# A change to a kernel

A Trainium2 kernel in raw Bass. Each change is traced through the code before it is run; then its result is given, and at the end why.

## The inputs

From the reference program:

~~~python
kernel_name = 'mk_gps_d1_gnn_r8_a1f707'
~~~

The reference program's inputs, by name, type and shape:

~~~text
x: float32 [1250, 512]
src: int32 [40000]
dst: int32 [40000]
edge_attr_20: float32 [40000, 20]
edge_attr_3: float32 [40000, 3]
edge_weight: float32 [40000]
L0_gnn_W_in2f_s: float32 [128, 128]
L0_gnn_W_in2f_v: float32 [128, 128]
L0_gnn_Wf1: float32 [20, 128]
L0_gnn_bf1: float32 [128]
L0_gnn_Wf2: float32 [128, 768]
L0_gnn_bf2: float32 [768]
L0_gnn_W1_s: float32 [256, 128]
L0_gnn_W1_v: float32 [256, 128]
L0_gnn_W2_s: float32 [128, 128]
L0_gnn_W2_v: float32 [128, 128]
L0_mix_Wq: float32 [512, 512]
L0_mix_bq: float32 [512]
L0_mix_Wk: float32 [512, 512]
L0_mix_bk: float32 [512]
L0_mix_Wv: float32 [512, 512]
L0_mix_bv: float32 [512]
L0_mix_Wo: float32 [512, 512]
L0_mix_bo: float32 [512]
L0_mix_gamma: float32 [512]
L0_mix_beta: float32 [512]
L0_ffn_router_w: float32 [8, 512]
L0_ffn_w_gate: float32 [8, 512, 1024]
L0_ffn_w_up: float32 [8, 512, 1024]
L0_ffn_w_down: float32 [8, 1024, 512]
~~~

## The kernel

This version passes the check below. Parts that the changes do not touch are left out, as marked.

~~~python
from contextlib import ExitStack
import concourse.bass as bass
from concourse import mybir
import numpy as np
F32 = mybir.dt.float32
BF16 = mybir.dt.bfloat16
I32 = mybir.dt.int32
U32 = mybir.dt.uint32
ALU = mybir.AluOpType
ACT = mybir.ActivationFunctionType
AX = mybir.AxisListType
P = 128
N, D = 1250, 512
NC_, CR = 10, 125
DJ = D // P
# ... lines 16 to 25 left out
GC = FG * QC
NF = -(-NQ // FG)
W = 32
NG = -(-N // P)
TS = P // W
NB = NG * TS
# ... lines 32 to 35 left out
NS = 4 * TS
# ... lines 37 to 39 left out
SCOLS = -(-SMAX // P)
# ... lines 41 to 43 left out
R = 20
# ... lines 45 to 48 left out
GR = 16
GT = P // GR
ZG = -(-(NB + 1) * GT // P)
# ... lines 52 to 54 left out
EX, HID = 8, 1024
# ... lines 56 to 63 left out
COLS = [(0, 500), (500, 500), (1000, 250)]
BIG = 3.0e38
C_ID, C_TRI, C_IOTA = 0, P, 2 * P
C_REV = C_IOTA + NB
C_ONE = C_REV + EX
C_TILE = C_ONE + P
NKEEP = C_TILE + SCOLS
# ... lines 71 to 78 left out
def constants():
# ... lines 80 to 90 left out
    for d in range(ZI):
# ... lines 92 to 95 left out
        own = p % GT if d < ZG else p % GR
# ... lines 97 to 103 left out
class Chain:
    def __init__(self, eng, sem):
        self.eng, self.sem, self.n = eng, sem, 0
    def __call__(self, ins):
        self.n += 1
        ins.then_inc(self.sem, 1)
        self.eng.wait_ge(self.sem, self.n)
def gps_layer(nc, t, out):
    ctx = ExitStack()
    with ctx:
        def sb(name, shape, dt=F32):
            return ctx.enter_context(nc.sbuf_tensor(name, shape, dt))
        def sem(name):
            return ctx.enter_context(nc.semaphore(name))
# ... lines 118 to 122 left out
        psum = ctx.enter_context(nc.psum_tensor("psum", [P, 8 * 512], F32))
        bank = [psum[:, i * 512:(i + 1) * 512] for i in range(8)]
        const = sb("const", [P, NKEEP])
        ident = const[:, C_ID:C_ID + P]
        xrow = sb("xrow", [P, NC_, D])
        stats = sb("stats", [P, NC_, 6])
        mv = sb("mv", [P, NC_, 2])
        rstd = sb("rstd", [P, NC_])
        small = sb("small", [P, 4])
        st_group = sb("st_group", [1, SCOLS * P], I32)
# ... lines 133 to 138 stand in the diff
        bias = sb("bias", [P, D])
        wf2 = sb("wf2", [P, D])
        w_in = sb("w_in", [P, 2, P])
        w1 = sb("w1", [P, 4, P])
        w2 = sb("w2", [P, 2, P])
        routw = sb("routw", [P, DJ, EX])
        passed = sem("passed")
        def wait_alone(eng, s, value):
            eng.wait_ge(s, value)
            eng.sem_inc(passed, 1)
# ... lines 149 to 154 left out
        with ExitStack() as inner:
            def sbi(name, shape, dt=F32):
                return inner.enter_context(nc.sbuf_tensor(name, shape, dt))
# ... lines 158 to 169 left out
            place = sbi("place", [P, EK], I32)
            tri_b, sel_b, col_b = sbi("tri_b", [P, P], BF16), sbi("sel_b", [P, NB], BF16), sbi("col_b", [P, P + NB - 1], BF16)
            cnt_i, nt, off, end = sbi("edges_i", [P, 1], I32), sbi("nt", [P, 1]), sbi("off", [P, 1]), sbi("end", [P, 1])
            diag = sbi("diag", [P // 2, 3, NB])
            picked = sbi("picked", [P, ZI, NB])
# ... lines 175 to 180 stand in the diff
            spread = sbi("spread", [P, TS, NG])
            tb = sbi("tb", [P, TS + 1, SCOLS])
# ... lines 183 to 185 left out
            rsq, rn, rc = sbi("rsq", [P, GC, 3]), sbi("rn", [P, 2, GC]), sbi("rc", [P, GC])
# ... lines 187 to 201 left out
            qT = spare[:, 0:DJ * N].rearrange("p (m n) -> p m n", m=DJ)
            ke = spare[:, DJ * N:DJ * N + 2 * D].rearrange("p (a d) -> p a d", a=2)
            kt_ = sbi("kt_", [P, 2, D])
            kvb = sbi("kvb", [P, DJ, P + 2])
            zeros = xT[:].rearrange("p m n -> p (m n)")[:, 0:GR * RECW]
            qe, tab, y, ao = ke, ke, ks, kt_
            aoT = vs[:].rearrange("p a g d -> p (a g d)")[:, 0:2 * DJ * CR].rearrange("p (a j n) -> p a j n", a=2, j=DJ)
            member_s, cast_s, col_mm, counted, tile_mm, based, diag_s, row_mm = (sem(n_) for n_ in (
                "member_done", "constants_cast", "counts_mm", "tiles_counted", "tile_starts_mm", "bases_done", "diagonals", "rows_mm"))
# ... lines 211 to 225 stand in the diff
            k_mm, v_mm, k_biased, v_rows, k_exp, ks_rows, kv_mm, kvb_s = (sem(n_) for n_ in (
# ... lines 227 to 234 stand in the diff
            PB, TQ = (bank[0], bank[1], bank[2], bank[4]), bank[3]
            TAB = (bank[0], bank[1], bank[2], bank[4], bank[5])
            RING = len(PB)
            POS_AT = {u: range((u - 1) * 4, u * 4) for u in range(1, 11)}
# ... lines 239 to 250 stand in the diff
            PROJ_END = max(PROJ_AT) + 1
            KEYS_IN, ZEROS_OUT, QUERIES_IN = 6, 8, 16
            assert PROJ_END <= NQ
            with nc.Block() as block:
                @block.sync
                def _(sp):
# ... lines 257 to 260 left out
                    sp.dma_start(to_i[:, 0:EF], main("src")).then_inc(load_s, 16)
                    sp.wait_ge(cleared, 1)
                    sp.dma_start(to_i[:ELAST, EF:EK], last("src")).then_inc(load_s, 16)
                    sp.dma_start(sconst[:], t["consts"][:, NKEEP:]).then_inc(load_c, 16)
                    sp.dma_start(const[:], t["consts"][:, 0:NKEEP]).then_inc(load_c, 16)
# ... lines 266 to 349 left out
                def _(pe):
                    def quad(u):
# ... lines 352 to 356 left out
                        if u >= 2:
                            pe.wait_ge(x_read, u - 1)
                        nc.tensor.matmul(HP[u % 2][:, 0:k_ * P // W], fT[:k_, g % 2, u % FG, :], wf1[:k_, 0:k_ * P // W], start=True, stop=True).then_inc(quad_mm, 1)
                    def turn_edges(g):
                        pe.wait_ge(one_done, g + 1)
                        if g >= 1:
                            pe.wait_ge(f_done, g)
# ... lines 364 to 366 left out
                        ins.then_inc(raw_turned, 1)
                    def position(n_, b, c0, c1):
                        if n_ >= RING:
                            pe.wait_ge(pos_read, n_ - RING + 1)
                        nc.tensor.matmul(PB[n_ % RING][:, 0:c1 - c0], tri_b[:], member[:, b, c0:c1], start=True, stop=False)
                        nc.tensor.matmul(PB[n_ % RING][:, 0:c1 - c0], sel_b[:, b:b + 1].to_broadcast([P, P]), base[:, c0:c1],
                                         start=False, stop=True).then_inc(pos_mm, 1)
                    def turn_x(c):
# ... lines 375 to 381 stand in the diff
                            src = xn[:CR, c, 0:P] if j == 0 else xn[:CR, c, P + j - 1:D:3]
                            ins = nc.tensor.transpose(bank[c % 2][:, j * CR:(j + 1) * CR], src, const[:CR, C_ID:C_ID + CR])
                        ins.then_inc(pe_s, 1)
                    def table_rows(c):
                        pe.wait_ge(turned_copied, c + 1)
                        if c == 0:
                            pe.wait_ge(load_w, 16 * 2)
                        if c >= 1:
                            pe.wait_ge(table_copied, c)
# ... lines 391 to 393 left out
                        ins.then_inc(table_mm, 1)
# ... lines 395 to 400 stand in the diff
                            ins = nc.tensor.matmul(bank[c % 2][:CR, :], xT[:, j, c * CR:(c + 1) * CR], wk[:, j, :],
                                                   start=(j == 0), stop=(j == DJ - 1))
                        ins.then_inc(k_mm, 1)
                    def values(c):
                        if c == 0:
                            pe.wait_ge(table_copied, NC_)
# ... lines 407 to 412 left out
                    def kv_sums(c):
                        pe.wait_ge(v_rows, c + 1)
                        pe.wait_ge(ks_rows, c + 1)
                        for g in range(DJ):
                            ins = nc.tensor.matmul(bank[4 + g // 2][:, (g % 2) * 256:(g % 2) * 256 + P + 1], ks[:CR, c % 2, g * P:(g + 1) * P],
                                                   vs[:CR, c % 2, g, 0:P + 1], start=(c == 0 and g % 2 == 0), stop=(c == NC_ - 1),
                                                   skip_group_check=True)
                        ins.then_inc(kv_mm, 1)
                    def queries(i):
                        m, n0, nn = QS[i]
# ... lines 423 to 466 left out
                    nc.tensor.matmul(bank[MM][:, 320:321], sconst[:, C_TRI2 - NKEEP:C_TRI2 - NKEEP + P], nt[:], start=True, stop=True).then_inc(tile_mm, 1)
                    pe.wait_ge(diag_s, 1)
                    nc.tensor.matmul(bank[MM][:, 328:328 + 3 * NB], const[:P // 2, C_ONE:C_ONE + P], diag[:].rearrange("p a b -> p (a b)"),
                                     start=True, stop=True).then_inc(row_mm, 1)
# ... lines 471 to 475 left out
                    for u in range(NQ):
                        if u:
                            quad(u)
                        if u % FG == 2 and u // FG + 1 < NF:
# ... lines 480 to 488 stand in the diff
                            ins.then_inc(tabs_mm, 1)
                        if u in TURN_AT:
                            turn_x(TURN_AT[u])
                        if u - 1 in TURN_AT:
                            table_rows(TURN_AT[u - 1])
                        if u in K_AT:
                            keys(K_AT[u])
                        if u in V_AT:
# ... lines 497 to 507 left out
                        if u - 1 in PROJ_AT:
# ... lines 509 to 518 stand in the diff
                        if g >= 2:
                            act.wait_ge(quad_mm, (g - 1) * FG)
                        n_ = min(FG, NQ - g * FG)
                        if g == NF - 1:
                            nc.scalar.copy(fT[:W, g % 2, n_ - 1, :], TQ[:W, (n_ - 1) * P:n_ * P])
                            n_ -= 1
                        nc.scalar.copy(fT[:, g % 2, 0:n_, :], TQ[:, 0:n_ * P].rearrange("p (i e) -> p i e", e=P)).then_inc(f_done, 1)
                    def softplus(u):
                        n_ = P * min(QC, EK - u * QC)
                        x, l = HP[u % 2][:, 0:n_], soft[:, u % 2, 0:n_]
                        act.wait_ge(quad_mm, u + 1)
                        if u >= 2:
# ... lines 531 to 540 stand in the diff
                        if c == 0:
                            act.wait_ge(zeroed, 16 * ZI)
                            act.wait_ge(zeros_out, 16 * (NBLK - MINBLK))
                        nc.scalar.copy(xT[:, :, c * CR:(c + 1) * CR],
                                       bank[c % 2][:, 0:DJ * CR].rearrange("p (j n) -> p j n", j=DJ)).then_inc(turned_copied, 1)
                    def copy_table(c):
# ... lines 547 to 549 left out
                        nc.scalar.mul(tab[:CR, c % 2, :], bank[2][:CR, :], float(P) ** -0.5).then_inc(table_copied, 1)
                    def key_exp(c):
                        act.wait_ge(k_biased, c + 1)
                        if c < 2:
# ... lines 554 to 561 stand in the diff
                        act.wait_ge(q_biased, i + 1)
                        if i < 2:
                            act.wait_ge(ks_rows, NC_)
# ... lines 565 to 572 stand in the diff
                        if c >= 2:
                            act.wait_ge(p_mm, c - 1)
                        if c == 0:
                            act.wait_ge(kv_mm, NC_)
                        nc.scalar.copy(aoT[:, c % 2, :, :], bank[2][:, 0:DJ * CR].rearrange("p (j n) -> p j n", j=DJ)).then_inc(o_turned, 1)
# ... lines 578 to 585 stand in the diff
                    nc.scalar.copy(col_b[:], sconst[:, C_COL - NKEEP:C_COL - NKEEP + P + NB - 1])
                    nc.scalar.copy(tri_b[:], const[:, C_TRI:C_TRI + P])
                    nc.scalar.copy(sel_b[:], sconst[:, C_SEL - NKEEP:C_SEL - NKEEP + NB]).then_inc(cast_s, 1)
                    lengths(0)
                    copy_edges(0)
                    for u in range(NQ + 1):
# ... lines 592 to 594 left out
                            lengths(u // FG + 1)
                        if u % FG == 2 and u // FG + 1 < NF:
# ... lines 597 to 604 stand in the diff
                        if u - 1 in TURN_AT:
                            copy_table(TURN_AT[u - 1])
                        if u in K_AT:
                            key_exp(K_AT[u])
# ... lines 609 to 615 left out
                def _(dve):
                    link = Chain(dve, chain)
                    def weights_a(g):
# ... lines 619 to 621 left out
                        nc.vector.memset(r[:, 0:n_, RONE], 1.0).then_inc(one_done, 1)
# ... lines 623 to 636 left out
                    def equal(u):
                        iota = const[:, C_IOTA:C_IOTA + W].unsqueeze(1)
# ... lines 639 to 643 left out
                    def record(u):
# ... lines 645 to 649 left out
                        dve.wait_ge(eq_done, u + 1)
                        if u % FG == 0:
                            dve.wait_ge(cc_done, u // FG + 1)
                        nc.vector.tensor_tensor(r[:, :, RO:RDST].rearrange("p j (v w) -> p j v w", v=4),
                                                eq[:, u % 2, 0:n_].unsqueeze(2).to_broadcast([P, n_, 4, W]),
                                                cc[:, u // FG % 2, u % FG * QC:u % FG * QC + n_, :].unsqueeze(3).to_broadcast([P, n_, 4, W]), ALU.mult).then_inc(hot_done, 1)
                        dve.wait_ge(quad_ln, u + 1)
                        nc.vector.scalar_tensor_tensor(r[:, :, 0:P], HP[u % 2][:, 0:n_ * P].rearrange("p (j f) -> p j f", j=n_), 0.0,
                                                       soft[:, u % 2, 0:n_ * P].rearrange("p (j f) -> p j f", j=n_),
                                                       ALU.max, ALU.add).then_inc(x_read, 1)
                    def position(n_, b, c0, c1):
                        dve.wait_ge(pos_mm, n_ + 1)
                        if n_ >= 2:
# ... lines 663 to 673 stand in the diff
                        link(nc.vector.tensor_scalar(passes[:], cnt_i[0:1, 0:1], (NS // TS).bit_length() - 1, None, ALU.arith_shift_right))
                        link(nc.vector.tensor_tensor(tile1[:], ng, first[:].unsqueeze(2).to_broadcast([P, NG, TS]), ALU.add))
                        link(nc.vector.tensor_scalar(tile0[:].rearrange("p g j -> p (g j)"), nrow[:, 1, :], 1.0 / P, None, ALU.mult))
                        link(nc.vector.tensor_tensor(tile0[:], tile0[:], first[:].unsqueeze(2).to_broadcast([P, NG, TS]), ALU.subtract))
                        for j in range(SCOLS):
                            s = const[:, C_TILE + j:C_TILE + j + 1].to_broadcast([P, NG])
# ... lines 680 to 719 left out
                    def query_bias(i):
                        m, n0, nn = QS[i]
                        dve.wait_ge(q_mm, i + 1)
                        nc.vector.tensor_scalar(qT[:, m, n0:n0 + nn], bank[i % 2][:, 0:nn], bq[:, m:m + 1], None, ALU.add).then_inc(q_biased, 1)
                    def query_rows(i):
                        m, n0, nn = QS[i]
# ... lines 726 to 814 left out
                    for u in range(NQ + 1):
# ... lines 816 to 825 left out
                        if u - 1 in POS_AT and u not in POS_AT:
                            dve.wait_ge(pos_read, 2 * NB)
# ... lines 828 to 834 left out
                        if u == ROOT_AT:
# ... lines 836 to 838 left out
                            nc.vector.tensor_scalar(rstd[:CR, :], mv[:CR, :, 1], EPS, None, ALU.add).then_inc(var_ready, 1)
                            link(nc.vector.memset(kvb[:], 0.0))
                            link(nc.vector.memset(vs[:], 1.0))
                        if u in NORM_AT:
                            dve.wait_ge(root_done, 1)
# ... lines 844 to 849 stand in the diff
                            dve.wait_ge(tabs_mm, 1)
                            for j in range(TS):
                                nc.vector.tensor_copy(st_tile[:, j, :], TAB[j][0:1, 0:SCOLS * P])
                            nc.vector.tensor_scalar(st_group[:], TAB[TS][0:1, 0:SCOLS * P], float(NG - 1), None, ALU.min).then_inc(tabs_done, 1)
                        if u in K_AT:
                            keys(K_AT[u])
                            constants_in(K_AT[u])
                        if u in V_AT:
# ... lines 858 to 873 left out
        shared = w_ctx.enter_context(nc.sbuf_tensor("shared", [P, max(3 * DJ * HID, NG * 8 * P)], F32))
# ... lines 875 to 880 left out
        with ExitStack() as agg_ctx:
            agg = shared[:, 0:NG * 8 * P].rearrange("p (g c) -> p g c", g=NG)
            with ExitStack() as edge_ctx:
                def sbe(name, shape, dt=F32):
# ... lines 885 to 899 stand in the diff
                    return eng.value_load(passes[0:1, 0:1], min_val=MINIT, max_val=MAXIT)
                with nc.Block() as block:
                    @block.sync
                    def _(sp):
                        n = n_passes(sp)
                        def load(u, st):
                            for j in range(TS):
                                tile = sp.value_load(st_tile[0:1, j, bass.ds(st, 1)], min_val=0, max_val=NT - 1)
                                sp.dma_start(er[:, u, j, :], edge_list[bass.ds(tile * P, P), :]).then_inc(rec_in[u], 16)
                        for u in range(NU - 1):
                            load(u, u)
                        with sp.Fori(0, n) as it:
                            for u in range(NU):
                                wait_alone(sp, summed, it * NU + (u + 2))
                                load((u + NU - 1) % NU, it * NU + (u + NU - 1))
                        for u in range(NU):
                            wait_alone(sp, rec_in[u], n * (16 * TS) + (16 * TS if u < NU - 1 else 0))
                    @block.gpsimd
                    def _(pool):
# ... lines 919 to 927 left out
                        with pool.Fori(0, n) as it:
                            for k in range(NS):
                                k7 = k + G - 1
                                if k7 % TS == 0:
                                    wait_alone(pool, rec_in[(k7 // TS) % NU], it * (16 * TS) + 16 * TS * (1 + k7 // NS))
                                wait_alone(pool, made, it * (2 * NS) + (2 * k + 1))
                                gather(k7 % NS)
                        for k in range(G):
                            wait_alone(pool, gathered[k], n * (16 * NS // G) + (16 if k < G - 1 else 0))
                    @block.scalar
                    def _(act):
                        n = n_passes(act)
                        def copy_hidden(u, st):
                            act.wait_ge(turned_h, st + 1)
                            act.wait_ge(w_mm, st * TS + TS)
                            nc.scalar.copy(hT[:, u % 2, :], TP[u % 2][:]).then_inc(h_done, 1)
                        def seed(k, q):
# ... lines 945 to 962 stand in the diff
                        def messages(k, q, st, landed):
                            m, w, g = msg[:, k % (2 * TS)], WP[k % TS], gat[:, k % G, :]
                            dve.wait_ge(w_mm, q + (2 * TS + 1))
                            dve.wait_ge(gathered[k % G], landed)
                            dve.wait_ge(summed, st + 1)
                            nc.vector.tensor_tensor(m[:, 0:8:7, :], g[:, 0:P].unsqueeze(1).to_broadcast([P, 2, P]),
                                                    w[:, 0:2 * P].rearrange("p (a f) -> p a f", a=2), ALU.mult).then_inc(made, 1)
                            nc.vector.tensor_tensor(m[:, 1:7, :].rearrange("p (a i) f -> p a i f", a=2),
# ... lines 971 to 991 stand in the diff
                        def turn_hidden(u, st, landed):
                            pe.wait_ge(rec_in[u], landed)
# ... lines 994 to 1003 stand in the diff
                            pe.wait_ge(made, st * (2 * TS) + 2 * TS)
# ... lines 1005 to 1040 stand in the diff
                        sp.dma_start(w[0][:], view[:, 0:nj, :]).then_inc(w_in_s[0], 16)
# ... lines 1042 to 1066 stand in the diff
                sT = sbn("sT", [P, N])
                vT = sbn("vT", [P, 3, N])
# ... lines 1069 to 1092 left out
                with nc.Block() as block:
# ... lines 1094 to 1106 left out
                    def _(pe):
                        def layer(k):
                            n0, nn = COLS[k]
# ... lines 1110 to 1160 left out
                    def _(act):
                        nc.scalar.preload_act_table_set("natural_log_exp_and_others")
                        def layer(k):
                            n0, nn = COLS[k]
# ... lines 1165 to 1202 left out
                    def _(dve):
                        link = Chain(dve, nchain)
                        nc.vector.memset(zero_i[:], 0).then_inc(zero_done, 1)
                        def soft(k):
                            n0, nn = COLS[k]
# ... lines 1208 to 1292 left out
        with ExitStack() as inner:
            def sbi(name, shape, dt=F32):
                return inner.enter_context(nc.sbuf_tensor(name, shape, dt))
# ... lines 1296 to 1301 left out
            ids_in, z_in, turned, zt_done, gu_mm, silu_done, hid_slots, y_mm, y_bank, y_out = (sem(n_) for n_ in (
# ... lines 1303 to 1458 left out
~~~

## The check

Each version is built for the chip and then run in the instruction-level simulator with its race detector on. The run must end, and the outputs must be finite and agree with the reference within bounds. A version can fail by a data race, a semaphore race, a deadlock, NaN or inf, wrong values, a read of memory that it has not written, or a refusal by the build. The simulator fills memory that was never written with NaN and refuses most reads of bytes that still belong to an earlier tile.

## Change 1, to the kernel above

~~~diff
--- before.py
+++ after.py
@@ -133,6 +133,7 @@
         scratch = sb("scratch", [P, TS * SCOLS * P])
         st_tile = scratch[0:1, :].bitcast(I32).rearrange("p (j s) -> p j s", j=TS)
         passes = sb("passes", [1, 1], I32)
+        perm = sb("perm", [1, NB], I32)
         gates = sb("gates", [P, NC_, 2])
         slots = sb("slots", [P, NC_, 2], I32)
         starts = sb("starts", [1, EX + 1], I32)
@@ -175,6 +176,9 @@
             tail, tail_r, tail_ok = sbi("tail", [P, ZI]), sbi("tail_r", [P, ZI]), sbi("tail_ok", [P, ZI])
             tail_i, rest_i, zero_at = sbi("tail_i", [P, ZI], I32), sbi("rest_i", [P, ZI], I32), sbi("zero_at", [P, ZI], I32)
             nrow = sbi("nrow", [P, 3, NB])
+            key_row, key, rank = sbi("key_row", [P // 2, NB]), sbi("key", [P // 2, 1]), sbi("rank", [P // 2, 1])
+            beats, order = sbi("beats", [P // 2, NB]), sbi("order", [P // 2, NB])
+            sorted_ = sbi("sorted", [P // 2, 3, NB])
             ns, ends, first = sbi("ns", [P, NG]), sbi("ends", [P, NG]), sbi("first", [P, NG])
             past, inside = sbi("past", [P, SCOLS, NG]), sbi("inside", [P, SCOLS, NG])
             tile0, tile1 = sbi("tile0", [P, NG, TS]), sbi("tile1", [P, NG, TS])
@@ -211,15 +215,16 @@
             pos_mm, pos_read, placed_cols, zero_idx, zeros_made, zeroed = (sem(n_) for n_ in (
                 "positions_mm", "positions_read", "places_done", "zero_rows_found", "tail_zeros", "tail_zeros_out"))
             raw_in = [sem("edges_in0"), sem("edges_in1")]
-            cleared, wf1_clear, one_done, raw_turned, f_done, sq_done, len_ln, inv_len, cc_done= (sem(n_) for n_ in (
+            cleared, wf1_clear, one_done, raw_turned, f_done, sq_done, inv_len, cc_done= (sem(n_) for n_ in (
                 "inputs_cleared", "radial_weights_cleared", "ones_column", "edges_turned", "edges_copied",
-                "squares_done", "length_log", "inverse_length", "factors_done"))
+                "squares_done", "inverse_length", "factors_done"))
             tabs_s, tabs_mm, tabs_done = sem("tables_found"), sem("tables_mm"), sem("tables_done")
-            quad_mm, quad_abs, quad_exp, eq_done, quad_ln, x_read, hot_done = (sem(n_) for n_ in (
-                "radial_mm", "radial_abs", "radial_exp", "equal_done", "radial_ln", "records_made", "onehots_done"))
+            ranked, sort_mm = sem("buckets_ranked"), sem("sorted_mm")
+            quad_mm, eq_done, quad_ln, x_read, hot_done = (sem(n_) for n_ in (
+                "radial_mm", "equal_done", "radial_ln", "records_made", "onehots_done"))
             placed = [sem(f"records_placed{i}") for i in range(3)]
             chain, added_in = sem("front_chain"), sem("residual_constants")
-            var_ready, root_ln, root_done, mean_s, pe_s = (sem(n_) for n_ in ("var_ready", "norm_log", "norm_root", "norm_done", "turned"))
+            var_ready, root_done, mean_s, pe_s = (sem(n_) for n_ in ("var_ready", "norm_root", "norm_done", "turned"))
             turned_copied, table_mm, table_copied, table_out = (
                 sem("turned_copied"), sem("table_mm"), sem("table_copied"), [sem("table_out0"), sem("table_out1")])
             load_m, load_q, zeros_out = sem("load_m"), sem("load_q"), sem("zero_rows_out")
@@ -227,8 +232,7 @@
                 "k_mm", "v_mm", "k_biased", "v_rows", "k_exp", "ks_rows", "kv_mm", "kv_diag"))
             q_mm, q_biased, q_exp, q_rows = (sem(n_) for n_ in ("q_mm", "q_biased", "q_exp", "q_done"))
             o_mm, o_norm, o_turn, o_turned, p_mm, y_done = (sem(n_) for n_ in ("o_mm", "o_norm", "o_turn", "o_turned", "p_mm", "y_done"))
-            mvar, mlog, mroot = sem("mix_var"), sem("mix_log"), sem("mix_root")
-            achain = sem("mix_chain_a")
+            mvar, mroot, achain = sem("mix_var"), sem("mix_root"), sem("front_chain_a")
             QS = [(m, n0, nn) for m in range(DJ) for n0, nn in COLS]
             HP = bank[6:8]
             CC, MM = 64, 5
@@ -239,12 +243,13 @@
             STAT_AT = {2: (0, 1), 3: (2, 3), 4: (4, 5), 5: (6, 7), 6: (8, 9)}
             ROOT_AT = 7
             NORM_AT = {8: (0, 1), 9: (2, 3), 10: (4, 5), 11: (6, 7), 12: (8, 9)}
-            TABS_AT = 11
-            TURN_AT = {12 + c: c for c in range(NC_)}
-            TURN_END = 12 + NC_
-            K_AT = {TURN_END + 1 + 2 * c: c for c in range(NC_)}
-            V_AT = {TURN_END + 2 + 2 * c: c for c in range(NC_)}
-            KV_END = TURN_END + 2 * NC_ + 1
+            SORT_AT = 17
+            TURN_AT = {11 + c: c for c in range(NC_)}
+            TURN_END = 11 + NC_
+            TABS_AT = TURN_END + 2
+            K_AT = {TURN_END + 3 + 2 * c: c for c in range(NC_)}
+            V_AT = {TURN_END + 4 + 2 * c: c for c in range(NC_)}
+            KV_END = TURN_END + 2 * NC_ + 3
             Q_AT = {KV_END + 1 + i: i for i in range(len(QS))}
             HEAD_AT = {KV_END + 1 + len(QS) + 2 * c: c for c in range(NC_)}
             PROJ_AT = {u + 1: c for u, c in HEAD_AT.items()}
@@ -375,7 +380,6 @@
                         pe.wait_ge(mean_s, c + 1)
                         if c == 0:
                             pe.wait_ge(pos_read, 2 * NB)
-                            pe.wait_ge(tabs_done, 1)
                         if c >= 2:
                             pe.wait_ge(turned_copied, c - 1)
                         for j in range(DJ):
@@ -395,6 +399,7 @@
                     def keys(c):
                         if c == 0:
                             pe.wait_ge(load_m, 16 * 7)
+                            pe.wait_ge(tabs_done, 1)
                         if c >= 2:
                             pe.wait_ge(k_biased, c - 1)
                         for j in range(DJ):
@@ -480,9 +485,14 @@
                             turn_edges(u // FG + 1)
                         for b in POS_AT.get(u, ()):
                             position(NB + b, b, CC, EK)
+                        if u == SORT_AT + 1:
+                            pe.wait_ge(ranked, 1)
+                            nc.tensor.matmul(bank[MM][:, 0:3 * NB], const[:P // 2, C_ONE:C_ONE + P], sorted_[:].rearrange("p a b -> p (a b)"),
+                                             start=True, stop=True).then_inc(sort_mm, 1)
                         if u == TABS_AT:
                             pe.wait_ge(tabs_s, 1)
-                            pe.wait_ge(pos_read, 2 * NB)
+                            pe.wait_ge(turned_copied, NC_)
+                            pe.wait_ge(table_copied, NC_)
                             for k in range(TS + 1):
                                 for j in range(SCOLS):
                                     ins = nc.tensor.matmul(TAB[k][0:1, j * P:(j + 1) * P], tb[:, k, j:j + 1], ident, start=True, stop=True)
@@ -509,10 +519,10 @@
                             project(PROJ_AT[u - 1])
                 @block.scalar
                 def _(act):
+                    alink = Chain(act, achain)
                     def lengths(g):
                         act.wait_ge(sq_done, g + 1)
-                        nc.scalar.activation(rn[:, g % 2, :], rn[:, g % 2, :], ACT.Ln).then_inc(len_ln, 1)
-                        act.wait_ge(len_ln, g + 1)
+                        alink(nc.scalar.activation(rn[:, g % 2, :], rn[:, g % 2, :], ACT.Ln))
                         nc.scalar.activation(rn[:, g % 2, :], rn[:, g % 2, :], ACT.Exp, scale=-0.5).then_inc(inv_len, 1)
                     def copy_edges(g):
                         act.wait_ge(raw_turned, g + 1)
@@ -531,10 +541,8 @@
                             act.wait_ge(x_read, u - 1)
                         if u == 0:
                             act.wait_ge(wf1_clear, 1)
-                        nc.scalar.activation(l, x, ACT.Abs).then_inc(quad_abs, 1)
-                        act.wait_ge(quad_abs, u + 1)
-                        nc.scalar.activation(l, l, ACT.Exp, scale=-1.0).then_inc(quad_exp, 1)
-                        act.wait_ge(quad_exp, u + 1)
+                        alink(nc.scalar.activation(l, x, ACT.Abs))
+                        alink(nc.scalar.activation(l, l, ACT.Exp, scale=-1.0))
                         nc.scalar.activation(l, l, ACT.Ln, scale=0.5, bias=half[:, 0:1]).then_inc(quad_ln, 1)
                     def copy_x(c):
                         act.wait_ge(pe_s, c + 1)
@@ -554,8 +562,7 @@
                             act.wait_ge(table_out[c], 16 * (NC_ // 2))
                         else:
                             act.wait_ge(ks_rows, c - 1)
-                        nc.scalar.activation(ke[:CR, c % 2, :], kt_[:CR, c % 2, :], ACT.Relu, scale=-1.0).then_inc(achain, 1)
-                        act.wait_ge(achain, c + 1)
+                        alink(nc.scalar.activation(ke[:CR, c % 2, :], kt_[:CR, c % 2, :], ACT.Relu, scale=-1.0))
                         nc.scalar.activation(ke[:CR, c % 2, :], ke[:CR, c % 2, :], ACT.Exp, scale=-1.0).then_inc(k_exp, 1)
                     def query_exp(i):
                         m, n0, nn = QS[i]
@@ -565,8 +572,7 @@
                         else:
                             act.wait_ge(q_rows, i - 1)
                         e = qe[:, i % 2, 0:nn]
-                        nc.scalar.activation(e, qT[:, m, n0:n0 + nn], ACT.Relu, scale=-1.0).then_inc(achain, 1)
-                        act.wait_ge(achain, NC_ + i + 1)
+                        alink(nc.scalar.activation(e, qT[:, m, n0:n0 + nn], ACT.Relu, scale=-1.0))
                         nc.scalar.activation(e, e, ACT.Exp, scale=-1.0).then_inc(q_exp, 1)
                     def copy_o(c):
                         act.wait_ge(o_turn, c + 1)
@@ -578,8 +584,7 @@
                     def root(c):
                         r = rstd[:CR, c:c + 1]
                         act.wait_ge(mvar, c + 1)
-                        nc.scalar.activation(r, r, ACT.Ln).then_inc(mlog, 1)
-                        act.wait_ge(mlog, c + 1)
+                        alink(nc.scalar.activation(r, r, ACT.Ln))
                         nc.scalar.activation(r, r, ACT.Exp, scale=-0.5).then_inc(mroot, 1)
                     nc.scalar.preload_act_table_set("natural_log_exp_and_others")
                     act.wait_ge(load_c, 16 * 2)
@@ -597,8 +602,7 @@
                             copy_edges(u // FG + 1)
                         if u == ROOT_AT:
                             act.wait_ge(var_ready, 1)
-                            nc.scalar.activation(rstd[:CR, :], rstd[:CR, :], ACT.Ln).then_inc(root_ln, 1)
-                            act.wait_ge(root_ln, 1)
+                            alink(nc.scalar.activation(rstd[:CR, :], rstd[:CR, :], ACT.Ln))
                             nc.scalar.activation(rstd[:CR, :], rstd[:CR, :], ACT.Exp, scale=-0.5).then_inc(root_done, 1)
                         if u in TURN_AT:
                             copy_x(TURN_AT[u])
@@ -663,11 +667,25 @@
                             dve.wait_ge(pos_read, n_ - 1)
                         nc.vector.copy_predicated(place_f[:, n_ % 2, c0:c1], member[:, b, c0:c1].bitcast(mybir.dt.uint16),
                                                   PB[n_ % RING][:, 0:c1 - c0]).then_inc(pos_read, 1)
+                    def ranks():
+                        h_ = P // 2
+                        iota = const[:h_, C_IOTA:C_IOTA + NB]
+                        own = const[:h_, C_TILE:C_TILE + 1]
+                        nc.vector.scalar_tensor_tensor(key_row[:], bank[MM][:h_, 328:328 + NB], float(P // 2), iota, ALU.mult, ALU.subtract)
+                        link(nc.vector.scalar_tensor_tensor(key[:], nt[:h_], float(P // 2), own, ALU.mult, ALU.subtract))
+                        link(nc.vector.tensor_scalar(beats[:], key_row[:], key[:, 0:1], None, ALU.is_gt))
+                        link(nc.vector.tensor_reduce(rank[:], beats[:], AX.X, ALU.add))
+                        link(nc.vector.tensor_scalar(order[:], iota, rank[:, 0:1], None, ALU.is_equal))
+                        for k, v in enumerate((nt[:h_], off[:h_], own)):
+                            ins = nc.vector.tensor_scalar(sorted_[:, k, :], order[:], v[:, 0:1], None, ALU.mult)
+                        ins.then_inc(ranked, 1)
                     def tables():
-                        dve.wait_ge(row_mm, 1)
-                        link(nc.vector.tensor_copy(nrow[:].rearrange("p a b -> p (a b)"), bank[MM][:, 328:328 + 3 * NB]))
+                        dve.wait_ge(sort_mm, 1)
+                        link(nc.vector.tensor_copy(nrow[:].rearrange("p a b -> p (a b)"), bank[MM][:, 0:3 * NB]))
+                        nc.vector.tensor_copy(perm[:], nrow[0:1, 2, :])
                         ng = nrow[:, 0, :].rearrange("p (g j) -> p g j", j=TS)
                         link(nc.vector.tensor_reduce(ns[:], ng, AX.X, ALU.max))
+                        link(nc.vector.tensor_scalar(ns[:], ns[:], 1.0, None, ALU.max))
                         link(nc.vector.tensor_tensor_scan(ends[:], ns[:], ns[:], 0.0, ALU.add, ALU.max))
                         link(nc.vector.tensor_tensor(first[:], ends[:], ns[:], ALU.subtract))
                         link(nc.vector.tensor_scalar(cnt_i[0:1, 0:1], ends[0:1, NG - 1:NG], float(NS // TS - 1), None, ALU.add))
@@ -844,6 +862,8 @@
                             for c in NORM_AT[u]:
                                 nc.vector.tensor_scalar(xn[:CR, c, :], xrow[:CR, c, :], mv[:CR, c, 0:1], rstd[:CR, c:c + 1],
                                                         ALU.subtract, ALU.mult).then_inc(mean_s, 1)
+                        if u == SORT_AT:
+                            ranks()
                         if u == TABS_AT - 1:
                             tables()
                         if u == TABS_AT:
@@ -885,15 +905,15 @@
                     return edge_ctx.enter_context(nc.sbuf_tensor(name, shape, dt))
                 NU = NS // TS
                 G = 8
-                LEAD, TURN_J, SUM_J, ADD_J = 3, 0, 3, 3
+                LEAD = 3
                 er = sbe("er", [P, NU, TS, RECW])
                 hT = sbe("hT", [P, 2, TS * P])
                 gat = sbe("gat", [P, G, D])
                 msg = sbe("msg", [P, 2 * TS, 8, P])
                 rec_in = [sem(f"records_loaded{u}") for u in range(NU)]
                 gathered = [sem(f"gathered{j}") for j in range(G)]
-                turned_h, h_done, w_mm, made, summed, sums_read, opened, seeded = (sem(n_) for n_ in (
-                    "hidden_turned", "hidden_copied", "filters_mm", "messages_made", "summed", "sums_read", "banks_opened", "bias_seeded"))
+                turned_h, h_done, w_mm, made, summed, sums_read, opened, seeded, msg_clear = (sem(n_) for n_ in (
+                    "hidden_turned", "hidden_copied", "filters_mm", "messages_made", "summed", "sums_read", "banks_opened", "bias_seeded", "messages_cleared"))
                 WP, TP = bank[0:4], bank[4:6]
                 SUMS = psum[:, 6 * 512:8 * 512]
                 def n_passes(eng):
@@ -945,18 +965,25 @@
                             if not (isinstance(q, int) and q < TS):
                                 act.wait_ge(made, q * 2 - 2 * (TS - 1))
                             nc.scalar.copy(WP[k % TS][:], bias[:]).then_inc(seeded, 1)
+                        def store_sums(st):
+                            b = act.value_load(st_group[0:1, bass.ds(st, 1)], min_val=0, max_val=NG - 1)
+                            act.wait_ge(summed, st + 3)
+                            act.wait_ge(sums_read, st + 1)
+                            nc.scalar.copy(agg[:, bass.ds(b, 1), :].rearrange("p b c -> p (b c)"), SUMS).then_inc(sums_read, 1)
+                        act.sem_inc(sums_read, 1)
                         act.wait_ge(opened, 1)
-                        for k in range(TS):
-                            seed(k, k)
                         for st in range(2):
                             copy_hidden(st, st)
+                        for k in range(TS + LEAD):
+                            seed(k, k)
                         with act.Fori(0, n) as it:
                             for u in range(NU):
                                 for j in range(TS):
-                                    k = u * TS + j
+                                    k = u * TS + j + LEAD
                                     seed(k, it * NS + (k + TS))
-                                    if j == 0:
+                                    if j == 1:
                                         copy_hidden(u, it * NU + (u + 2))
+                                store_sums(it * NU + u)
                     @block.vector
                     def _(dve):
                         n = n_passes(dve)
@@ -971,21 +998,14 @@
                                                     g[:, P:D].rearrange("p (i f) -> p i f", i=3).unsqueeze(1).to_broadcast([P, 2, 3, P]),
                                                     w[:, 2 * P:4 * P].rearrange("p (a f) -> p a f", a=2).unsqueeze(2).to_broadcast([P, 2, 3, P]),
                                                     ALU.mult).then_inc(made, 1)
-                        def add_sums(st):
-                            b = dve.value_load(st_group[0:1, bass.ds(st, 1)], min_val=0, max_val=NG - 1)
-                            dve.wait_ge(summed, st + 3)
-                            dve.wait_ge(sums_read, st + 1)
-                            a = agg[:, bass.ds(b, 1), :].rearrange("p b c -> p (b c)")
-                            nc.vector.tensor_tensor(a, a, SUMS, ALU.add).then_inc(sums_read, 1)
-                        nc.vector.memset(agg[:], 0.0).then_inc(sums_read, 1)
+                        nc.vector.memset(msg[:, 0, 0:4, :], 0.0).then_inc(msg_clear, 1)
+                        dve.wait_ge(opened, 1)
                         for k in range(LEAD):
                             messages(k, k, 0, 16)
                         with dve.Fori(0, n) as it:
                             for k in range(NS):
                                 kl = k + LEAD
                                 messages(kl % NS, it * NS + kl, it * NU + kl // TS, it * (16 * NS // G) + 16 * (1 + kl // G))
-                                if k % TS == ADD_J:
-                                    add_sums(it * NU + k // TS)
                     @block.tensor
                     def _(pe):
                         n = n_passes(pe)
@@ -994,10 +1014,7 @@
                             for j in range(TS):
                                 ins = nc.tensor.transpose(TP[u % 2][:, j * P:(j + 1) * P], er[:, u, j, 0:P], ident)
                             ins.then_inc(turned_h, 1)
-                        def filters(k, q, st):
-                            if k % TS == 0:
-                                pe.wait_ge(h_done, st + 1)
-                            pe.wait_ge(seeded, q + 1)
+                        def filters(k):
                             nc.tensor.matmul(WP[k % TS][:], hT[:, (k // TS) % 2, (k % TS) * P:(k % TS + 1) * P], wf2[:],
                                              start=False, stop=True, skip_group_check=True).then_inc(w_mm, 1)
                         def sums(u, st):
@@ -1005,36 +1022,51 @@
                             pe.wait_ge(sums_read, st + 1)
                             for j in range(TS):
                                 nc.tensor.matmul(SUMS[j * W:(j + 1) * W, 0:4 * P], er[:, u, j, RO:RO + W],
-                                                 msg[:, (u % 2) * TS + j, 0:4, :].rearrange("p c f -> p (c f)"), start=True, stop=True)
+                                                 msg[:, (u % 2) * TS + j, 0:4, :].rearrange("p c f -> p (c f)"),
+                                                 start=False, stop=True, skip_group_check=True)
                             for v in range(1, 4):
                                 for j in range(TS):
                                     ins = nc.tensor.matmul(SUMS[j * W:(j + 1) * W, 4 * P:8 * P].rearrange("w (c f) -> w c f", f=P)[:, 0:v + 1:v, :],
                                                            er[:, u, j, RO + v * W:RO + (v + 1) * W],
                                                            msg[:, (u % 2) * TS + j, 3 + v:8:4 - v, :],
-                                                           start=(v == 1), stop=(v == 3), skip_group_check=True)
+                                                           start=False, stop=(v == 3), skip_group_check=True)
                             ins.then_inc(summed, 1)
                         pe.sem_inc(w_mm, 2 * TS)
                         pe.sem_inc(summed, 2)
                         for st in range(2):
                             turn_hidden(st, st, 16 * TS)
                         for k in range(TS):
-                            ins = nc.tensor.matmul(WP[k][:], ident, wf2[:], start=True, stop=True)
+                            nc.tensor.matmul(WP[k][:], ident, wf2[:], start=True, stop=True)
+                        pe.wait_ge(msg_clear, 1)
+                        for k in range(2):
+                            ins = nc.tensor.matmul(SUMS[:, k * 4 * P:(k + 1) * 4 * P], ident, msg[:, 0, 0:4, :].rearrange("p c f -> p (c f)"),
+                                                   start=True, stop=True)
                         ins.then_inc(opened, 1)
+                        pe.wait_ge(h_done, 1)
+                        pe.wait_ge(seeded, LEAD)
                         for k in range(LEAD):
-                            filters(k, k, 0)
+                            filters(k)
                         with pe.Fori(0, n) as it:
                             for u in range(NU):
                                 st = it * NU + u
-                                for j in range(TS):
-                                    kl = u * TS + j + LEAD
-                                    filters(kl % NS, it * NS + kl, it * NU + kl // TS)
-                                    if j == TURN_J:
-                                        turn_hidden((u + 2) % NU, st + 2, it * (16 * TS) + 16 * TS * (1 + (u + 2) // NU))
-                                    if j == SUM_J:
-                                        sums(u, st)
+                                pe.wait_ge(seeded, st * TS + TS)
+                                filters(u * TS + LEAD)
+                                pe.wait_ge(h_done, st + 2)
+                                pe.wait_ge(seeded, st * TS + (TS + LEAD))
+                                for k in range(LEAD):
+                                    filters((u + 1) * TS + k)
+                                turn_hidden((u + 2) % NU, st + 2, it * (16 * TS) + 16 * TS * (1 + (u + 2) // NU))
+                                sums(u, st)
             aggT = agg_ctx.enter_context(nc.sbuf_tensor("aggT", [P, 8, NG * P], F32))
-            agg_turned, agg_copied, w_scaled = sem("sums_turned"), sem("sums_copied"), sem("node_weights")
+            agg_turned, placed_a, placed_b, w_scaled, parted = (sem(n_) for n_ in (
+                "sums_turned", "sums_placed_a", "sums_placed_b", "node_weights", "groups_parted"))
             with nc.Block() as block:
+                def place_sums(eng, copy, i, g, half_, done):
+                    src = bank[i % 4 * 2 + half_][:].rearrange("p (c j w) -> p c w j", c=4, j=TS)
+                    for j in range(TS):
+                        b = eng.value_load(perm[0:1, g * TS + j:g * TS + j + 1], min_val=0, max_val=NB - 1)
+                        ins = copy(aggT[:].rearrange("p c (w b) -> p c w b", b=NB)[:, half_ * 4:half_ * 4 + 4, :, bass.ds(b, 1)], src[:, :, :, j:j + 1])
+                    ins.then_inc(done, 1)
                 @block.sync
                 def _(sp):
                     for w, view, nj in w_views:
@@ -1042,25 +1074,31 @@
                 @block.vector
                 def _(dve):
                     a, b = float(2 * P) ** -0.5, float(P) ** -0.5
+                    for g in reversed(range(1, NG)):
+                        nc.vector.tensor_tensor(agg[:, g, :], agg[:, g, :], agg[:, g - 1, :], ALU.subtract).then_inc(parted, 1)
                     nc.vector.tensor_scalar(w1[:, 0, :], w1[:, 0, :], Y0 * a, None, ALU.mult)
                     nc.vector.tensor_scalar(w1[:, 1, :], w1[:, 1, :], a / float(np.sqrt(3.0)), None, ALU.mult)
                     nc.vector.tensor_scalar(w1[:, 2, :], w1[:, 2, :], a, None, ALU.mult)
                     nc.vector.tensor_scalar(w1[:, 3, :], w1[:, 3, :], Y0 * a, None, ALU.mult)
                     nc.vector.tensor_scalar(w2[:], w2[:], b, None, ALU.mult).then_inc(w_scaled, 1)
+                    for i, g in enumerate(reversed(range(NG))):
+                        dve.wait_ge(agg_turned, i + 1)
+                        place_sums(dve, nc.vector.tensor_copy, i, g, 1, placed_b)
                 @block.tensor
                 def _(pe):
-                    for b in range(NG):
-                        if b >= 4:
-                            pe.wait_ge(agg_copied, b - 3)
+                    for i, g in enumerate(reversed(range(NG))):
+                        pe.wait_ge(parted, min(i + 1, NG - 1))
+                        if i >= 4:
+                            pe.wait_ge(placed_a, i - 3)
+                            pe.wait_ge(placed_b, i - 3)
                         for c in range(8):
-                            ins = nc.tensor.transpose(psum[:, (b % 4) * 1024 + c * P:(b % 4) * 1024 + (c + 1) * P], agg[:, b, c * P:(c + 1) * P], ident)
+                            ins = nc.tensor.transpose(psum[:, (i % 4) * 1024 + c * P:(i % 4) * 1024 + (c + 1) * P], agg[:, g, c * P:(c + 1) * P], ident)
                         ins.then_inc(agg_turned, 1)
                 @block.scalar
                 def _(act):
-                    for b in range(NG):
-                        act.wait_ge(agg_turned, b + 1)
-                        sums_ = psum[:, (b % 4) * 1024:(b % 4 + 1) * 1024].rearrange("p (c j w) -> p c w j", c=8, j=TS)
-                        nc.scalar.copy(aggT[:].rearrange("p c (w b) -> p c w b", b=NB)[:, :, :, b * TS:(b + 1) * TS], sums_).then_inc(agg_copied, 1)
+                    for i, g in enumerate(reversed(range(NG))):
+                        act.wait_ge(agg_turned, i + 1)
+                        place_sums(act, nc.scalar.copy, i, g, 0, placed_a)
             with ExitStack() as node_ctx:
                 def sbn(name, shape, dt=F32):
                     return node_ctx.enter_context(nc.sbuf_tensor(name, shape, dt))
~~~

### Trace

1. Hunks in order.
 - `perm` is a new [1,40] I32 tile. Five sorting tiles plus `sorted_` are added.
 - Semaphores `len_ln`, `quad_abs`, `quad_exp`, `root_ln` and `mlog` go; `ranked` and `sort_mm` come, and `achain` is renamed.
 - Schedule: `SORT_AT` 17, `TURN_AT` 11..20, `TABS_AT` 23, `K_AT` from 24.
 - PE: the `tabs_done` wait moves from `turn_x` to `keys`, a sort matmul goes into bank 5, and the waits at `TABS_AT` change.
 - ACT: pairs go through `alink`.
 - DVE: `ranks()`, `tables()` from sorted rows, `ns` floored at 1.
 - Edge block: `store_sums` on ACT, running sums in banks 6 and 7, no clear of `agg`, PE filters regrouped.
 - Node block: differences of `agg`, permuted placement by ACT and DVE.

2. Schedule length. The printed formulas give `KV_END` = 21+20+3 = 44, heads 57..75, last projection 76, `PROJ_END` 77 (76 before). `assert PROJ_END <= NQ` needs `NQ`, whose line is left out. The old code only shows NQ ≥ 76. `fT[:W, g % 2, n_ - 1, :]` in the last group shows that the last quad holds one column. If QC is 4 (a 512-column bank over 128), EK = 4(NQ-1)+1, and 40000 edges would give EK 313 and NQ 79. Plausible but not proven; a small residual risk.

3. `alink`. `Chain` increments its semaphore and waits for its own count on ACT, the only printed producer. The old waits `c + 1` and `NC_ + i + 1` on `achain` are both replaced, so no stale absolute count is printed. Each Ln/Abs/Relu result is awaited before the next activation reads it.

4. Does `ranks()` read bank 5 columns 328:368 before `row_mm`? Its own wait is gone from `tables`. But PE issues that matmul before the u loop, and the second-pass `position` matmuls (u = 1..10) come after it. DVE waits `pos_mm` for those, up to n_ = 79, before u = 17. The Trainium skill (TensorE) says matmuls complete in program order, so `pos_mm` covers `row_mm`. Bank 5 is next written by the sort matmul, after `ranked`.

5. `ranks()` values. `key_row` = 64·nt − b and `key` = 64·nt − p are distinct. `rank` counts larger keys, so 40 buckets get ranks 0..39, descending. Partitions 40..63, with no bucket, have nt 0 as far as the shapes suggest; their key −p loses to all 40, rank ≥ 40, and `order` is empty. `key_row` is not linked, but the linked `key` follows it on the in-order DVE queue, so its completion comes after. The three `sorted_` writes share the final `ranked` in the same way. The operands are PSUM+SBUF with one PSUM tensor input, legal. The ones matmul has K = 64, N = 120, one bank.

6. `tables()` at u = 22 waits `sort_mm`, issued by PE at u = 18. The nrow copy is linked before `perm`, `ns` and the rest read it. PE at 23 waits `tabs_s`, then `turned_copied` 10 (banks 0,1) and `table_copied` 10 (bank 2). Bank 4 is free because `turn_x(0)` already waited `pos_read` 2·NB. Bank 5's reader finished before `tabs_s`. `keys(0)` at 24 waits `tabs_done`, so TAB reads end before banks 0 and 1 are rewritten; kv sums come later still.

7. Could the earlier `turn_x(0)` at u = 11 deadlock? It needs `mean_s` 1 (DVE u = 8) and all position reads. The last positions are issued by PE at u = 10, and the DVE line for `u - 1 in POS_AT and u not in POS_AT` settles them at 11. `copy_x(0)` still waits `zeroed` and `zeros_out`, whose issuers are left out; nothing printed ties them to u = 12.

8. PSUM opening in the edge block. DVE clears `msg[:, 0, 0:4, :]`, half of msg slot 0, `msg_clear`; PE multiplies ident by it with start=True into both banks over 128 partitions, setting all bits over zeros. DVE waits `opened` before `messages(0)` overwrites the slot. Later sums all use start=False, so they add. No other start=True hits banks 6 and 7.

9. Edge block, prologue. ACT copies hidden 0 and 1 (w_mm already 8), seeds 0..3 freely, then seeds 4, 5, 6 at made 2, 4, 6. PE waits `seeded` 3 and runs filters 0..2; DVE makes messages 0..2. This closes.

10. Trip st = 0. PE: seeded 4, filter 3; h_done 2, seeded 7, filters 4..6; turn_hidden(2); sums(0) at made 8 (message 3 needs filter 3) and sums_read 1 from `act.sem_inc`. ACT: seed 7 at made 8, seed 8 at made 10, copy_hidden(2) at turned_h 3 and w_mm 12, seeds 9 and 10 at made 12 and 14 (messages 5 and 6, filters done), then the store at summed 3. Trip st = 1: seeded 8, h_done 3, seeded 11, sums at sums_read 2. General st: PE never needs more than 4st+7 seeds, and those rest on messages up to 4st+2. Last trip: ACT's last seed needs message 4·st+6, which is DVE's final message. No cycle.

11. Overwrites. turn_hidden(st+2) rewrites TP[st%2] after `h_done` st+2, so copy_hidden(st) is complete. hT[st%2] is rewritten at w_mm 4st+12, after filter 4st+3. For u = 3, k = 16..18 gives hT slot 0 and WP 0..2, correct. SUMS is written only after the store's `sums_read`; the store begins only after `summed`.

12. Is every `agg` group written with the memset gone? `ns` is at least 1, so each group owns a step; its last store leaves the prefix through that group. Trailing steps go to group 9 by the clamp. Differences run g = 9..1, each reading an unmodified g−1. `parted` min(i+1, 9) matches g = 9−i. No NaN is left.

13. Placement. Transposed columns are c·128 + j·32 + w; `src` [128,4,32,1] matches the destination slice, b = perm[4g+j] in 0..39, all forty covered. ACT takes even banks and DVE odd ones; PE waits both `placed` counts i−3 before reuse. Each engine makes 40 unrolled `value_load`s; sync already unrolls 28. The register limit is not given, so this rests open without evidence of a refusal.

14. Weighing. No fault follows from printed lines. Unseen: NQ, register supply, row order in `diag`. The riskiest new access is the ACT read of running sums, closed by `act.wait_ge(summed, st + 3)` together with PE's `pe.wait_ge(sums_read, st + 1)`. The forecast is a pass.

Verdict before the run: it passes the check (chance of passing: 80 in 100).

### Result

The version passed the check.

## Why change 1 passed

A near version failed with a data race:

~~~text
PsumBankConflict: PSUM bank conflict (core 0): DVE READ(psum) and the earlier Activation READ(psum) both use PSUM bank 0, partitions 0-31, and nothing orders them: the earlier instruction is Activation instruction #911 and engine DVE is only synchronized with Activation instructions through #910.
Prior Instruction I-7091 : ACT TensorCopy out=[dt.float32@aggT_set:R[Activation_tmp_7094][[10240, 128], [40, 256]]] in=[dt.float32@psum_set:[[4096, 128], [128, 8], [1, 32]]] 
Current Instruction I-6695 : DVE TensorCopy out=[dt.float32@aggT_set:R[DVE_tmp_6698][[10240, 128], [40, 256]]] in=[dt.float32@psum_set+64:[[4096, 128], [128, 8], [1, 32]]] 
~~~

From that version to this one:

~~~diff
--- before.py
+++ after.py
@@ -1062,9 +1062,9 @@
                 "sums_turned", "sums_placed_a", "sums_placed_b", "node_weights", "groups_parted"))
             with nc.Block() as block:
-                def place_sums(eng, copy, i, g, quarters, done):
-                    src = psum[:, (i % 4) * 1024:(i % 4 + 1) * 1024].rearrange("p (c j w) -> p c w j", c=8, j=TS)
-                    for j in quarters:
+                def place_sums(eng, copy, i, g, half_, done):
+                    src = bank[i % 4 * 2 + half_][:].rearrange("p (c j w) -> p c w j", c=4, j=TS)
+                    for j in range(TS):
                         b = eng.value_load(perm[0:1, g * TS + j:g * TS + j + 1], min_val=0, max_val=NB - 1)
-                        ins = copy(aggT[:].rearrange("p c (w b) -> p c w b", b=NB)[:, :, :, bass.ds(b, 1)], src[:, :, :, j:j + 1])
+                        ins = copy(aggT[:].rearrange("p c (w b) -> p c w b", b=NB)[:, half_ * 4:half_ * 4 + 4, :, bass.ds(b, 1)], src[:, :, :, j:j + 1])
                     ins.then_inc(done, 1)
                 @block.sync
@@ -1084,5 +1084,5 @@
                     for i, g in enumerate(reversed(range(NG))):
                         dve.wait_ge(agg_turned, i + 1)
-                        place_sums(dve, nc.vector.tensor_copy, i, g, (2, 3), placed_b)
+                        place_sums(dve, nc.vector.tensor_copy, i, g, 1, placed_b)
                 @block.tensor
                 def _(pe):
@@ -1099,5 +1099,5 @@
                     for i, g in enumerate(reversed(range(NG))):
                         act.wait_ge(agg_turned, i + 1)
-                        place_sums(act, nc.scalar.copy, i, g, (0, 1), placed_a)
+                        place_sums(act, nc.scalar.copy, i, g, 0, placed_a)
             with ExitStack() as node_ctx:
                 def sbn(name, shape, dt=F32):
~~~

The easiest place to break is the evacuation of the transposed sums, which this change divides between ACT and DVE. Both engines start on the same `agg_turned` count, and nothing orders one against the other.

The line that keeps it right is `src = bank[i % 4 * 2 + half_][:]`. ACT passes `half_` 0 and reads the even bank of each pair; DVE passes 1 and reads the odd bank. The destination slice `half_ * 4:half_ * 4 + 4` keeps their writes to `aggT` apart. PE reuses a pair only after both `placed_a` and `placed_b` reach i − 3.

The near version split by `quarters`. Each copy took all eight chunks of 128 columns, so ACT (0, 1) and DVE (2, 3) each read both banks of the pair. The message names that pair: ACT I-7091 and DVE I-6695, both reading `psum_set` with step 128, count 8, the DVE read at +64, which is j = 2, on bank 0, partitions 0-31. The columns differ; the bank does not.

The deciding rule is in the message, and the Trainium skill (PSUM) agrees: two engines in one bank and quadrant collide, reads against reads and disjoint columns included.

On a chip. No chip run of this version is shown, and a pass in the simulator leaves that open.

The trace in hindsight. The forecast was right. Step 13 decided it with "ACT takes even banks and DVE odd ones", though it did not name the bank conflict this prevents, and step 14 put the riskiest access at the running sums instead. Recounted: `PROJ_END` is 77, ACT's four seeds in the loop at st = 0 wait `made` 8, 10, 12, 14 (step 10 calls each st a trip, but one Fori trip holds `NU` = 4 of them), and sync unrolls 12 + 16 = 28 loads. Step 2 guessed QC and NQ, whose lines are left out; step 5 relied on unprinted `const` and `diag` contents. The pass settles the `PROJ_END <= NQ` assertion and the build's acceptance of 40 `value_load`s on each engine.

To carry over. When a PSUM evacuation is divided between ACT and DVE without ordering between them, check that each engine's access pattern stays in its own bank or its own 32-partition quadrant; disjoint columns of one bank still collide, even for two reads.
